# The gather step that brings expert outputs back into the `pair` tiles by indirect DMA before the combine

A Trainium2 kernel in raw Bass, reviewed for correctness before it was run.

## The reference

~~~python
import numpy as np
import jax
import jax.numpy as jnp
def _softmax(x, axis=-1):
    return jax.nn.softmax(x, axis=axis)
def _gelu(x):
    return jax.nn.gelu(x, approximate=True)
def _silu(x):
    return jax.nn.silu(x)
def _sigmoid(x):
    return jax.nn.sigmoid(x)
def _layernorm(x, axis=-1, eps=1e-05):
    m = jnp.mean(x, axis=axis, keepdims=True)
    v = jnp.var(x, axis=axis, keepdims=True)
    return (x - m) / jnp.sqrt(v + eps)
def _scatter_add(tgt, idx, src, axis=0):
    return tgt.at[idx].add(src)
def _segment_sum(src, seg, n):
    return jax.ops.segment_sum(src, seg, n)
kernel_name = 'mk_seq_preln_d1_jaxref_r4_335a24'
def setup_inputs(seed: int=0):
    np.random.seed(seed)
    _w = jnp.asarray
    def _L0_attn_setup():
        import jax, jax.numpy as jnp
        from jax import lax
        import numpy as np
        D_MODEL, D_STATE, D_CONV, EXPAND = (256, 16, 4, 2)
        D_INNER = EXPAND * D_MODEL
        DT_RANK = D_MODEL // 16
        B_SZ, L_SEQ = (2, 512)
        def _selective_scan(u, dt, A, Bm, Cm, Dvec):
            def step(h, inputs):
                u_t, dt_t, B_t, C_t = inputs
                dA = jnp.exp(dt_t[:, :, None] * A[None])
                dBu = (dt_t * u_t)[:, :, None] * B_t[:, None, :]
                h = dA * h + dBu
                y = jnp.einsum('bdn,bn->bd', h, C_t)
                return (h, y)
            xs = (u.transpose(1, 0, 2), dt.transpose(1, 0, 2), Bm.transpose(1, 0, 2), Cm.transpose(1, 0, 2))
            h0 = jnp.zeros((u.shape[0], u.shape[2], A.shape[1]), u.dtype)
            _, ys = lax.scan(step, h0, xs)
            return ys.transpose(1, 0, 2) + u * Dvec
        key = jax.random.key(seed)
        ks = jax.random.split(key, 8)
        x = jax.random.normal(ks[0], (B_SZ, L_SEQ, D_MODEL), jnp.float32)
        inp = {'x': x, 'ln_g': jnp.ones((D_MODEL,), jnp.float32), 'ln_b': jnp.zeros((D_MODEL,), jnp.float32), 'W_in': jax.random.normal(ks[1], (2 * D_INNER, D_MODEL), jnp.float32) / np.sqrt(D_MODEL), 'conv_w': jax.random.normal(ks[2], (D_INNER, D_CONV), jnp.float32) / np.sqrt(D_CONV), 'conv_b': jnp.zeros((D_INNER,), jnp.float32), 'W_xp': jax.random.normal(ks[3], (DT_RANK + 2 * D_STATE, D_INNER), jnp.float32) / np.sqrt(D_INNER), 'W_dt': jax.random.normal(ks[4], (D_INNER, DT_RANK), jnp.float32) / np.sqrt(DT_RANK), 'b_dt': jax.random.normal(ks[5], (D_INNER,), jnp.float32) * 0.1 - 4.0, 'A_log': jnp.broadcast_to(jnp.log(jnp.arange(1, D_STATE + 1, dtype=jnp.float32)), (D_INNER, D_STATE)).copy(), 'D': jnp.ones((D_INNER,), jnp.float32), 'W_out': jax.random.normal(ks[6], (D_MODEL, D_INNER), jnp.float32) / np.sqrt(D_INNER)}
        return inp
    _L0_attn_in = _L0_attn_setup()
    def _L0_ffn_setup():
        import jax, jax.numpy as jnp
        import numpy as np
        EMBED = 256
        NUM_EXPERTS = 8
        TOP_K = 2
        key = jax.random.key(seed)
        ks = jax.random.split(key, 6)
        scale = EMBED ** (-0.5)
        return {'x': jax.random.normal(ks[0], (4, 1024, EMBED), jnp.float32), 'router_w': jax.random.normal(ks[1], (EMBED, NUM_EXPERTS), jnp.float32) * scale, 'router_b': jnp.zeros((NUM_EXPERTS,), jnp.float32), 'we_gate': jax.random.normal(ks[2], (NUM_EXPERTS, EMBED, EMBED), jnp.float32) * scale, 'we_up': jax.random.normal(ks[3], (NUM_EXPERTS, EMBED, EMBED), jnp.float32) * scale, 'we_down': jax.random.normal(ks[4], (NUM_EXPERTS, EMBED, EMBED), jnp.float32) * scale}
    _L0_ffn_in = _L0_ffn_setup()
    _d = {'L0_attn_x': _L0_attn_in['x'], 'L0_attn_ln_g': _L0_attn_in['ln_g'], 'L0_attn_ln_b': _L0_attn_in['ln_b'], 'L0_attn_W_in': _L0_attn_in['W_in'], 'L0_attn_conv_w': _L0_attn_in['conv_w'], 'L0_attn_conv_b': _L0_attn_in['conv_b'], 'L0_attn_W_xp': _L0_attn_in['W_xp'], 'L0_attn_W_dt': _L0_attn_in['W_dt'], 'L0_attn_b_dt': _L0_attn_in['b_dt'], 'L0_attn_A_log': _L0_attn_in['A_log'], 'L0_attn_D': _L0_attn_in['D'], 'L0_attn_W_out': _L0_attn_in['W_out'], 'L0_ffn_router_w': _L0_ffn_in['router_w'], 'L0_ffn_router_b': _L0_ffn_in['router_b'], 'L0_ffn_we_gate': _L0_ffn_in['we_gate'], 'L0_ffn_we_up': _L0_ffn_in['we_up'], 'L0_ffn_we_down': _L0_ffn_in['we_down']}
    _x0 = _d['L0_attn_x']
    _d['L0_attn_x'] = jax.random.normal(jax.random.fold_in(jax.random.key(seed), 1), (8, 1024, 256), dtype=_x0.dtype)
    del _x0
    return _d
def reference(L0_attn_x, L0_attn_ln_g, L0_attn_ln_b, L0_attn_W_in, L0_attn_conv_w, L0_attn_conv_b, L0_attn_W_xp, L0_attn_W_dt, L0_attn_b_dt, L0_attn_A_log, L0_attn_D, L0_attn_W_out, L0_ffn_router_w, L0_ffn_router_b, L0_ffn_we_gate, L0_ffn_we_up, L0_ffn_we_down):
    def _L0_attn_ref(x, ln_g, ln_b, W_in, conv_w, conv_b, W_xp, W_dt, b_dt, A_log, D, W_out):
        import jax, jax.numpy as jnp
        from jax import lax
        import numpy as np
        D_MODEL, D_STATE, D_CONV, EXPAND = (256, 16, 4, 2)
        D_INNER = EXPAND * D_MODEL
        DT_RANK = D_MODEL // 16
        B_SZ, L_SEQ = (2, 512)
        def _selective_scan(u, dt, A, Bm, Cm, Dvec):
            def step(h, inputs):
                u_t, dt_t, B_t, C_t = inputs
                dA = jnp.exp(dt_t[:, :, None] * A[None])
                dBu = (dt_t * u_t)[:, :, None] * B_t[:, None, :]
                h = dA * h + dBu
                y = jnp.einsum('bdn,bn->bd', h, C_t)
                return (h, y)
            xs = (u.transpose(1, 0, 2), dt.transpose(1, 0, 2), Bm.transpose(1, 0, 2), Cm.transpose(1, 0, 2))
            h0 = jnp.zeros((u.shape[0], u.shape[2], A.shape[1]), u.dtype)
            _, ys = lax.scan(step, h0, xs)
            return ys.transpose(1, 0, 2) + u * Dvec
        d_inner, d_conv = conv_w.shape
        dt_rank = W_dt.shape[1]
        d_state = A_log.shape[1]
        mu = jnp.mean(x, axis=-1, keepdims=True)
        var = jnp.mean(jnp.square(x - mu), axis=-1, keepdims=True)
        xn = (x - mu) * lax.rsqrt(var + 1e-05) * ln_g + ln_b
        xz = jnp.einsum('bld,ed->ble', xn, W_in)
        u, z = jnp.split(xz, 2, axis=-1)
        u_c = lax.conv_general_dilated(u.transpose(0, 2, 1), conv_w[:, None, :], window_strides=(1,), padding=[(d_conv - 1, 0)], feature_group_count=d_inner)
        u_c = jax.nn.silu((u_c + conv_b[None, :, None]).transpose(0, 2, 1))
        x_dbl = jnp.einsum('bld,ed->ble', u_c, W_xp)
        dt, Bm, Cm = jnp.split(x_dbl, [dt_rank, dt_rank + d_state], axis=-1)
        dt = jax.nn.softplus(jnp.einsum('blr,dr->bld', dt, W_dt) + b_dt)
        A = -jnp.exp(A_log)
        y = _selective_scan(u_c, dt, A, Bm, Cm, D)
        y = y * jax.nn.silu(z)
        out = jnp.einsum('ble,de->bld', y, W_out)
        return x + out
    def _L0_ffn_ref(x, router_w, router_b, we_gate, we_up, we_down):
        import jax, jax.numpy as jnp
        import numpy as np
        EMBED = 256
        NUM_EXPERTS = 8
        TOP_K = 2
        x_shape = x.shape
        x_flat = x.reshape(-1, x_shape[-1])
        num_tokens = x_flat.shape[0]
        router_logits = x_flat @ router_w + router_b
        topk_weights, topk_indices = jax.lax.top_k(router_logits, k=TOP_K)
        topk_weights = jax.nn.softmax(topk_weights, axis=-1)
        token_idx_mesh = jnp.repeat(jnp.arange(num_tokens), TOP_K)
        expert_idx_mesh = topk_indices.reshape(-1)
        sort_permutation = jnp.argsort(expert_idx_mesh)
        sorted_expert_idx = expert_idx_mesh[sort_permutation]
        sorted_token_idx = token_idx_mesh[sort_permutation]
        group_sizes = jnp.bincount(sorted_expert_idx, length=NUM_EXPERTS)
        sorted_tokens = x_flat[sorted_token_idx]
        ff_gate = jax.lax.ragged_dot(sorted_tokens, we_gate, group_sizes)
        ff_up = jax.lax.ragged_dot(sorted_tokens, we_up, group_sizes)
        activated = jax.nn.silu(ff_gate) * ff_up
        ff_out = jax.lax.ragged_dot(activated, we_down, group_sizes)
        sorted_weights = topk_weights.reshape(-1)[sort_permutation]
        ff_out = ff_out * sorted_weights[:, None]
        output_flat = jnp.zeros_like(x_flat).at[sorted_token_idx].add(ff_out)
        return output_flat.reshape(x_shape)
    x = L0_attn_x
    x = x + _L0_attn_ref(_layernorm(x, axis=-1), L0_attn_ln_g, L0_attn_ln_b, L0_attn_W_in, L0_attn_conv_w, L0_attn_conv_b, L0_attn_W_xp, L0_attn_W_dt, L0_attn_b_dt, L0_attn_A_log, L0_attn_D, L0_attn_W_out)
    x = x + _L0_ffn_ref(_layernorm(x, axis=-1), L0_ffn_router_w, L0_ffn_router_b, L0_ffn_we_gate, L0_ffn_we_up, L0_ffn_we_down)
    return x
_drawn_inputs = setup_inputs
def setup_inputs(seed=0):
    import zlib
    import numpy as np
    out = dict(_drawn_inputs(seed))
    spreads = {'L0_attn_ln_g': (1.0, 0.2),
     'L0_attn_ln_b': (0.0, 0.1),
     'L0_attn_conv_b': (0.0, 0.1),
     'L0_attn_D': (1.0, 0.6),
     'L0_ffn_router_b': (0.0, 0.8)}
    factors = {'L0_attn_b_dt': 64.0,
     'L0_attn_W_xp': 8.0,
     'L0_attn_W_dt': 8.0,
     'L0_attn_A_log': 2.717,
     'L0_ffn_router_w': 8.0,
     'L0_ffn_we_gate': 8.0,
     'L0_ffn_we_up': 8.0,
     'L0_ffn_we_down': 8.0}
    for name, (base, spread) in spreads.items():
        noise = np.random.default_rng([zlib.crc32(name.encode()), seed]).standard_normal(out[name].shape)
        drawn = base * np.exp(spread * noise) if base else spread * noise
        out[name] = jnp.asarray(drawn.astype(out[name].dtype))
    for name, factor in factors.items():
        out[name] = (out[name] * factor).astype(out[name].dtype)
    return out
~~~

## The kernel before

This version passed the check below.

Parts that the change does not touch are left out, as marked.

~~~python
from contextlib import ExitStack
import numpy as np
import concourse.bass as bass
from concourse import mybir
F32 = mybir.dt.float32
U32 = mybir.dt.uint32
ALU = mybir.AluOpType
ACT = mybir.ActivationFunctionType
AX_X = mybir.AxisListType.X
P = 128
BATCH, SEQ, DM = 8, 1024, 256
DI, NS, TAPS, RANK = 512, 16, 4, 16
NE = 8
T = 512
NQ = BATCH * SEQ // T
QT = T // P
DC = DM // P
CC = DI // P
R = 4
G = NS // R
J = P // 32
UN = CC * G
EPS = 1e-5
PAIRS = 2
GROUPS = NQ // PAIRS
NT = QT * PAIRS
NK = 2 * NT + NE - 1
SLOTS = NK * P
STAGES = NK + 3
FIRST = -UN - 3
SCATTER = 7
LG, PL = 5, 8
# ... lines 33 to 41 left out
ALL = [Group(i) for i in range(GROUPS)]
TOTAL_SLOTS = ALL[-1].gather + NT + 3
# ... lines 44 to 49 left out
FRONT_RING = {0: ["X0", "X1", "U0"], 3: ["W0"], 4: ["U1"], 5: ["W1"], 6: ["U2", "U3"], 7: ["W2"], 8: ["W3"], 9: ["P0"],
              10: ["D0", "D1"], 11: ["Z0", "Z1"], 12: ["Z2"], 13: ["Z3"], 14: ["D2", "D3"]}
TAIL_RING = {1: ["O0"], 2: ["O1"], 4: ["F0", "F1"], 5: ["R0"], 6: ["K0"]}
# ... lines 53 to 62 left out
RING = [item for s in range(FIRST, TOTAL_SLOTS) for item in ring_in(s)]
MADE = {item: k + 1 for k, item in enumerate(RING)}
TAKEN = {item: sum(evictor(o) == evictor(item) for o in RING[:k + 1]) for k, item in enumerate(RING)}
def mamba_moe(nc, x, w_in, w_xp, w_dt, w_out, w_moe, chan, a_log, ln_gb, r_w, r_b, consts, out):
    with ExitStack() as ctx:
        def sb(name, shape, dt=F32):
            return ctx.enter_context(nc.sbuf_tensor(name, shape, dt))
        def ps(name, shape):
            return ctx.enter_context(nc.psum_tensor(name, shape, F32))
        def sem(name):
            return ctx.enter_context(nc.semaphore(name))
# ... lines 74 to 138 left out
        posf = sb("posf", [P, 2, NT])
        pos = sb("pos", [P, 2, 2, NT], U32)
        past = sb("past", [P, NK, NE])
        tef = sb("tef", [P, NK])
# ... lines 143 to 154 left out
        bc_d = nc.dram_tensor("bc_d", (2 * NS, T), F32, kind="Internal").ap()
        dt_d = nc.dram_tensor("dt_d", (2, 2, CC, P, T), F32, kind="Internal").ap()
        x2_d = nc.dram_tensor("x2_d", (NQ, P, QT, DM), F32, kind="Internal").ap()
        sorted_x = [nc.dram_tensor(f"sorted_x{i}", (SLOTS, DM), F32, kind="Internal").ap() for i in range(2)]
        sorted_y = [nc.dram_tensor(f"sorted_y{i}", (SLOTS, DM), F32, kind="Internal").ap() for i in range(2)]
# ... lines 160 to 224 left out
        s_xr = [sem(f"s_xr{i}") for i in range(2)]
        s_pair = [sem(f"s_pair{i}") for i in range(2)]
        s_mix = sem("s_mix")
        s_comb = sem("s_comb")
# ... lines 229 to 240 left out
        def _(sp):
# ... lines 242 to 289 left out
            def load_tile(g, k):
# ... lines 291 to 298 left out
                sp.dma_start(w_e[:, v % 2, 0:DC * 2 * DM],
                             w_moe[bass.ds(e, 1), :, 0:DC * 2 * DM].rearrange("a p n -> p (a n)")).then_inc(s_wgu[v % 2], 16)
            def load_down(g, k):
                v = g.tiles + k
                e = sp.value_load(te[0:1, g.b, k:k + 1], min_val=0, max_val=NE - 1)
                wait(sp, s_td, v - 1)
                sp.dma_start(w_e[:, v % 2, DC * 2 * DM:DC * 3 * DM],
                             w_moe[bass.ds(e, 1), :, DC * 2 * DM:DC * 3 * DM].rearrange("a p n -> p (a n)")).then_inc(s_wdn[v % 2], 16)
            def store_tile(g, k):
                sp.wait_ge(s_xy, g.stages + k + 4)
# ... lines 309 to 656 left out
        def _(dve):
# ... lines 658 to 671 left out
            def scan(u, j):
# ... lines 673 to 678 left out
                if j == 3 and not first:
                    dve.wait_ge(s_carry3, UN * (q // 2) + n + 1)
                return dve.tensor_tensor_scan(out_ap, dA[:, j, :], hs[:, u % 3, j, :], init, ALU.mult, ALU.add)
            def unit_first(u):
                q, n = u // UN, u % UN
# ... lines 684 to 693 left out
                q, n = u // UN, u % UN
                g = n % G
                scan(u, 3).then_inc(s_h3, 1)
                scan(u, 2).then_inc(s_scan, 1)
                dve.wait_ge(s_scan, 2 * u + 2)
                if q % 2 == 0:
                    dve.tensor_copy(carry[:, n, 2:3], dA[:, 2, T - 1:T]).then_inc(s_carry, 1)
                dve.tensor_tensor(hs[:, u % 3, 2], dA[:, 2], c_bc[:, g, :], ALU.mult).then_inc(s_m2, 1)
            def round_off(v):
                dve.wait_ge(s_s, v + 1)
                dve.scalar_tensor_tensor(t_s[:], t_s[:], 1.0, t_e[:], ALU.subtract, ALU.subtract).then_inc(s_t, 1)
            def gated(q, c):
                dve.wait_ge(s_ymm, UN * q + G * (c + 1))
                dve.wait_ge(s_sz, q + 1)
                dve.tensor_tensor(sz[:, q % 2, c, :], yps[:], sz[:, q % 2, c, :], ALU.mult).then_inc(s_yg, 1)
            def residual(q, a):
                dve.wait_ge(s_xs, q + 1)
                dve.wait_ge(s_ring, MADE[q, f"O{a}"])
                dst = xs[:, q % 3, 2 * a:2 * a + 2, :]
                dve.tensor_tensor(dst, ring[:, :].rearrange("p (i d) -> p i d", d=DM), dst, ALU.add).then_inc(s_rdve, 1)
            def route(q):
                count = [LG * q]
                def then(ins):
                    ins.then_inc(s_lg, 1)
                    count[0] += 1
                    dve.wait_ge(s_lg, count[0])
                at = QT * (q % PAIRS)
                dve.wait_ge(s_ract, TAKEN[q, "R0"])
                then(dve.tensor_tensor(lg[:], lgr[:].rearrange("p (i e) -> p i e", e=NE),
                                       rb_s[:].unsqueeze(1).to_broadcast([P, QT, NE]), ALU.add))
                for i in range(QT):
                    last = dve.max(mx[:, i, :], lg[:, i, :])
                then(last)
                dve.tensor_tensor(gap[:, at:at + QT, 0], mx[:, :, 1], mx[:, :, 0], ALU.subtract).then_inc(s_gap, 1)
                for i in range(QT):
                    last = dve.max_index(ix[:, i, :], mx[:, i, :], lg[:, i, :])
                then(last)
                then(dve.tensor_copy(ixf[:], ix[:, :, 0:2]))
                for i in range(QT):
                    for k in range(2):
                        last = dve.tensor_scalar(hot[:, k, at + i, :], iota, ixf[:, i, k:k + 1], None, ALU.is_equal)
                then(last)
                dve.tensor_tensor(hot[:, 2, at:at + QT], hot[:, 0, at:at + QT], hot[:, 1, at:at + QT], ALU.add).then_inc(s_hot, 1)
            def weights(g):
                count = [3 * g.i]
                def then(ins):
                    ins.then_inc(s_w12, 1)
                    count[0] += 1
                    dve.wait_ge(s_w12, count[0])
                dve.wait_ge(s_ge, g.i + 1)
                w = w12[:, g.b]
                then(dve.tensor_scalar(w[:, 1, :], gap[:, :, 1], 1.0, 2.0, ALU.add, ALU.mult))
                then(dve.reciprocal(w[:, 0, :], w[:, 1, :]))
                then(dve.tensor_tensor(w[:, 1, :], w[:, 0, :], gap[:, :, 1], ALU.mult))
            def place(g):
                count = [PL * g.i]
                def then(ins):
                    ins.then_inc(s_place, 1)
                    count[0] += 1
                    dve.wait_ge(s_place, count[0])
                dve.wait_ge(s_ract, TAKEN[g.last, "K0"])
                then(dve.tensor_tensor(fill[:], r5[:, NT, :].unsqueeze(2).to_broadcast([P, NE, NT]),
                                       fills.unsqueeze(1).to_broadcast([P, NE, NT]), ALU.is_gt))
                then(dve.tensor_reduce(ntile[:], fill[:], AX_X, ALU.add))
                then(dve.tensor_tensor_scan(end[:], ones_e, ntile[:], 0.0, ALU.mult, ALU.add))
                then(dve.tensor_tensor(start[:], end[:], ntile[:], ALU.subtract))
                then(dve.scalar_tensor_tensor(row[:], start[:].unsqueeze(1).to_broadcast([P, NT, NE]), float(P),
                                              r5[:, 0:NT, :], ALU.mult, ALU.add))
                then(dve.tensor_tensor(row2[:], hot[:, 0:2], row[:].unsqueeze(1).to_broadcast([P, 2, NT, NE]), ALU.mult))
                dve.tensor_tensor(past[:], end[:].unsqueeze(1).to_broadcast([P, NK, NE]),
                                  iota_k.unsqueeze(2).to_broadcast([P, NK, NE]), ALU.is_le).then_inc(s_past, 1)
                then(dve.tensor_reduce(posf[:], row2[:], AX_X, ALU.add))
                dve.tensor_copy(pos[:, g.b], posf[:]).then_inc(s_pos, 1)
                dve.wait_ge(s_past, g.i + 1)
                then(dve.tensor_reduce(tef[:], past[:], AX_X, ALU.add))
                dve.tensor_scalar(te[:, g.b, :], tef[:], float(NE - 1), None, ALU.min).then_inc(s_te, 1)
            def activate(g, k):
                v = g.tiles + k
                dve.wait_ge(s_tanh, v + 1)
                dve.scalar_tensor_tensor(th[:, v % 2], th[:, v % 2], 1.0, p_g[:, 0:DC, :], ALU.add, ALU.mult).then_inc(s_ga, 1)
                dve.wait_ge(s_ga, v + 1)
                wait(dve, s_td, v - 1)
                dve.tensor_tensor(hT[:, v % 2], th[:, v % 2], p_g[:, DC:2 * DC, :], ALU.mult).then_inc(s_h, 1)
            def combine(g, i):
                v = g.tokens + i
                dve.wait_ge(s_xr[v % 2], by_parity(v))
                dve.wait_ge(s_pair[v % 2], 2 * by_parity(v))
                x_i = xr[:, v % 2, :]
                dve.scalar_tensor_tensor(x_i, pair[:, v % 2, 0, :], w12[:, g.b, 0, i:i + 1], x_i, ALU.mult, ALU.add).then_inc(s_mix, 1)
                dve.wait_ge(s_mix, v + 1)
                dve.scalar_tensor_tensor(x_i, pair[:, v % 2, 1, :], w12[:, g.b, 1, i:i + 1], x_i, ALU.mult, ALU.add).then_inc(s_comb, 1)
            for s in range(FIRST, TOTAL_SLOTS):
                q, n = s // UN, s % UN
                unit = 0 <= s < UN * NQ
                tail = 0 <= q - 1 < NQ
                if unit:
                    unit_first(s)
                for g, at in moe_at(s):
                    if 0 <= at - 2 < NK:
                        activate(g, at - 2)
                if unit:
                    unit_last(s)
                if n in (11, 15) and 0 <= q + 1 < NQ:
                    round_off(2 * (q + 1) + (n == 15))
                if unit and n in (4, 8, 12):
                    gated(q, n // G - 1)
                if tail and n == 0:
                    gated(q - 1, CC - 1)
                if tail and n in (1, 2):
                    residual(q - 1, n - 1)
                if tail and n == 2:
                    moments(1, q - 1)
                if tail and n == 5:
                    route(q - 1)
                for g in ALL:
                    if s == g.scatter[0] - 1:
                        place(g)
                    if s == g.scatter[0] + 1:
                        weights(g)
                if n == 13 and 0 <= q + 2 < NQ:
                    moments(0, q + 2)
                for g, i in gathered(s - 1):
                    combine(g, i)
        @block.gpsimd
        def _(pool):
            pool.memset(xf[:, 0, 0, :], 0.0).then_inc(s_init, 1)
            pool.memset(xd[:], 0.0).then_inc(s_init, 1)
            pool.memset(nhalf[:], -0.5).then_inc(s_init, 1)
            pool.memset(eps[:], EPS).then_inc(s_init, 1)
            pool.memset(one[:], 1.0).then_inc(s_init, 1)
            pool.memset(mone[:], -1.0).then_inc(s_init, 1)
            pool.memset(zero3[:], 0.0).then_inc(s_init, 1)
            pool.wait_ge(s_init, 7)
            def deviation(k, q):
                count = [(9 if k == 0 else 3) * q]
                def col(i):
                    return rst[:, k, :, i]
                def then(dst, a, b, op):
                    pool.tensor_tensor(dst, a, b, op).then_inc(s_pow[k], 1)
                    count[0] += 1
                    pool.wait_ge(s_pow[k], count[0])
                pool.wait_ge(s_mv[k], q + 1)
                wait(pool, s_xs if k == 0 else s_xf, q)
                mean, var = mv[:, k, :, 0], mv[:, k, :, 1]
                then(col(0), var, eps[:], ALU.add)
                then(col(1), col(0), nhalf[:], ALU.pow)
                then(col(2), mean, col(1), ALU.mult)
                if k == 1:
                    pool.tensor_tensor(col(3), col(2), mone[:], ALU.mult).then_inc(s_rs[k], 1)
                    return
                then(col(9), col(2), mone[:], ALU.mult)
                then(col(8), col(1), one[:], ALU.add)
                then(col(4), col(1), col(1), ALU.mult)
                then(col(6), col(4), var, ALU.mult)
                then(col(10), col(6), eps[:], ALU.add)
                then(col(3), col(10), nhalf[:], ALU.pow)
                pool.tensor_tensor(col(5), col(1), col(3), ALU.mult)
                pool.tensor_tensor(col(7), col(9), col(3), ALU.mult).then_inc(s_rs[k], 1)
            def drive(u):
                q, n = u // UN, u % UN
                c, g = n // G, n % G
                pool.wait_ge(s_rdtu[c % 2], 64 * (2 * q + c // 2 + 1))
                pool.wait_ge(s_b[g], 64 * (q + 1))
                wait(pool, s_ymm, u - 2)
                for a in (0, 2):
                    pool.tensor_tensor(hs[:, u % 3, a:a + 2], rep_dtu[:, c % 2, a:a + 2],
                                       b_bc[:, g, :].unsqueeze(1).to_broadcast([P, 2, T]), ALU.mult).then_inc(s_dbu, 1)
            def weigh(u):
                q, n = u // UN, u % UN
                g = n % G
                pool.wait_ge(s_h3, u + 1)
                pool.wait_ge(s_c[g], 64 * (q + 1))
                if q % 2 == 0:
                    pool.tensor_copy(carry[:, n, 3:4], hs[:, u % 3, 3, T - 1:T]).then_inc(s_carry3, 1)
                    pool.wait_ge(s_carry3, UN * (q // 2) + n + 1)
                pool.tensor_tensor(hs[:, u % 3, 3], hs[:, u % 3, 3], c_bc[:, g, :], ALU.mult).then_inc(s_hp, 1)
            def dtu(q, h):
                v = 2 * q + h
                pool.wait_ge(s_l, v + 1)
                pool.wait_ge(s_t, v + 1)
                pool.tensor_tensor(dtub[:], dtub[:], t_s[:], ALU.subtract).then_inc(s_sp, 1)
                pool.wait_ge(s_sp, 2 * v + 1)
                pool.tensor_tensor(dtb[:], dtb[:], dtub[:], ALU.add).then_inc(s_sp, 1)
                pool.wait_ge(s_sp, 2 * v + 2)
                pool.wait_ge(s_uc, q + 1)
                pool.tensor_tensor(dtub[:], dtb[:], uc[:, q % 2, 2 * h:2 * h + 2, :], ALU.mult).then_inc(s_dt, 1)
            def scatter(g, i):
                pool.wait_ge(s_pos, g.i + 1)
                pool.sem_inc(s_free, 1)
                for k in range(2):
                    pool.indirect_dma_start(out=sorted_x[g.b], out_offset=bass.IndirectOffsetOnAxis(ap=pos[:, g.b, k, i:i + 1], axis=0),
                                            in_=xf[:, (g.first + i // QT) % 2, i % QT, :], in_offset=None).then_inc(s_sct, 16)
            def gather(g, i):
                v = g.tokens + i
                for b in range(2):
                    pool.wait_ge(s_ys[b], 16 * ((NK * (g.i + 1) + 1 - b) // 2))
                wait(pool, s_comb, v - 1)
                pool.sem_inc(s_free, 1)
                for k in range(2):
                    pool.indirect_dma_start(out=pair[:, v % 2, k, :], out_offset=None, in_=sorted_y[g.b],
                                            in_offset=bass.IndirectOffsetOnAxis(ap=pos[:, g.b, k, i:i + 1], axis=0)).then_inc(s_pair[v % 2], 16)
            for s in range(FIRST, TOTAL_SLOTS):
                q, n = s // UN, s % UN
                if n == 14 and 0 <= q + 2 < NQ:
                    deviation(0, q + 2)
                if n == 3 and 0 <= q - 1 < NQ:
                    deviation(1, q - 1)
                if 0 <= s + 1 < UN * NQ:
                    drive(s + 1)
                if 0 <= s < UN * NQ:
                    weigh(s)
                if n in (11, 15) and 0 <= q + 1 < NQ:
                    dtu(q + 1, int(n == 15))
                for g, i in scattered(s):
                    if s == g.scatter[0]:
                        pool.wait_ge(s_zero, 32)
                    scatter(g, i)
                for g, i in gathered(s):
                    gather(g, i)
def program(nc, args):
    mamba_moe(nc, *args)
def kernel(**inputs):
    import concourse.bacc as bacc
    from concourse.bass_utils import run_bass_kernel_spmd
    i = {k[3:]: np.asarray(v) for k, v in inputs.items()}
    def rows(a, k):
        return a.reshape(k, P, -1).transpose(1, 0, 2)
    def cols(a, k):
        return a.reshape(k, P).T
    w_dt = np.zeros((P, DI), np.float32)
    w_dt[:RANK] = i["attn_W_dt"].T
    chan = np.concatenate([rows(i["attn_conv_w"], CC)] + [cols(i[n], CC)[:, :, None] for n in
                          ("attn_conv_b", "attn_b_dt", "attn_D")], axis=2)
    a_log = i["attn_A_log"].reshape(CC, J, 32, G, R).transpose(4, 2, 0, 3, 1).reshape(P, UN, J)
    moe = np.concatenate(
        [np.concatenate([i["ffn_we_gate"], i["ffn_we_up"]], axis=2).reshape(NE, DC, P, 2 * DM).transpose(0, 2, 1, 3).reshape(NE, P, -1),
         i["ffn_we_down"].reshape(NE, DC, P, DM).transpose(0, 2, 1, 3).reshape(NE, P, -1)], axis=2)
    lane = np.arange(P)
    consts = np.concatenate([np.eye(P), lane[:, None] % 32 == np.arange(32)[None, :],
                             lane[:, None] < lane[None, :], np.ones((P, P)), np.tile(np.arange(NE), (P, 1)),
                             np.ones((P, NE)), np.tile(P * np.arange(NT), (P, 1)), np.tile(np.arange(NK), (P, 1))],
                            axis=1).astype(np.float32)
    arrays = {
        "x": i["attn_x"],
        "w_in": rows(i["attn_W_in"].T, DC),
        "w_xp": rows(i["attn_W_xp"].T, CC),
        "w_dt": w_dt,
        "w_out": rows(i["attn_W_out"].T, CC),
        "w_moe": moe,
        "chan": chan,
        "a_log": a_log,
        "ln_gb": np.stack([cols(i["attn_ln_g"], DC), cols(i["attn_ln_b"], DC)], axis=1),
        "r_w": rows(i["ffn_router_w"], DC),
        "r_b": np.broadcast_to(i["ffn_router_b"], (P, NE)),
        "consts": consts,
    }
    arrays = {k: np.ascontiguousarray(v) for k, v in arrays.items()}
    nc = bacc.Bacc("TRN2", target_bir_lowering=False, num_devices=1)
    args = [nc.dram_tensor(f"in_{k}", a.shape, mybir.dt.from_np(a.dtype), kind="ExternalInput").ap()
            for k, a in arrays.items()]
    args.append(nc.dram_tensor("out_0", (BATCH, SEQ, DM), F32, kind="ExternalOutput").ap())
    order = ["x", "w_in", "w_xp", "w_dt", "w_out", "w_moe", "chan", "a_log", "ln_gb", "r_w", "r_b", "consts"]
    assert list(arrays) == order
    program(nc, args)
    r = run_bass_kernel_spmd(nc, [{f"in_{k}": a for k, a in arrays.items()}], core_ids=[0])
    return r.results[0]["out_0"]
~~~

## The change

After the expert tiles have been stored to `sorted_y`, the Pool queue fetches, for each 128-token tile, the two expert output rows of every token. It uses two indirect DMAs indexed by `pos`, and this version issues them with an add as their compute operation. The rows land in a double-buffered `pair` tile. VectorE then weights the rows with `w12` and adds them to the residual `xr`.

~~~diff
--- before.py
+++ after.py
@@ -890,9 +890,9 @@
                 wait(pool, s_comb, v - 1)
                 pool.sem_inc(s_free, 1)
                 for k in range(2):
                     pool.indirect_dma_start(out=pair[:, v % 2, k, :], out_offset=None, in_=sorted_y[g.b],
-                                            in_offset=bass.IndirectOffsetOnAxis(ap=pos[:, g.b, k, i:i + 1], axis=0)).then_inc(s_pair[v % 2], 16)
+                                            in_offset=bass.IndirectOffsetOnAxis(ap=pos[:, g.b, k, i:i + 1], axis=0), compute_op=ALU.add).then_inc(s_pair[v % 2], 16)
             for s in range(FIRST, TOTAL_SLOTS):
                 q, n = s // UN, s % UN
                 if n == 14 and 0 <= q + 2 < NQ:
                     deviation(0, q + 2)
~~~

## The check

The check is the build for the chip, then a run in the instruction-level simulator with its race detector on. The run must end, and the outputs must be finite and agree with the reference within bounds. The ways it can end:

A. it passes
B. a data race: two accesses to the same memory (SBUF, PSUM or DRAM) that nothing orders, a PSUM bank conflict among them
C. a semaphore race: a wait that different increments can meet, or an increment or clear that is not ordered with a wait and can change what the wait sees
D. deadlock or hang: instructions wait on each other for ever, whether the build finds the cycle, the simulator stops, or the run times out
E. NaN or inf turns up in an output or on the way
F. wrong values: finite, but they differ from the reference by more than the check allows
G. a read of memory that was never written or still holds another tile's data, or an access out of bounds
H. the build refuses the kernel: no space, an operand or instruction that the hardware rules do not allow, or a check of the builder such as low-precision accumulation
I. the chip stops the program with an error

## The review, before the run

The edit gives both gathers in `gather` the argument `compute_op=ALU.add`. The DMA no longer overwrites `pair[:, v % 2, k, :]`. It reads that destination, adds the gathered row and writes back, so what matters is what `pair` holds when each gather starts.

**Contents of `pair` before the first use.** The Pool prologue clears or fills `xf[:, 0, 0, :]`, `xd`, `nhalf`, `eps`, `one`, `mone` and `zero3`, and then runs `pool.wait_ge(s_init, 7)`. Seven memsets match seven increments, and `pair` is not among them. In the shown code the gathers are the only writers of `pair`, and `combine` only reads it. Under the plain copy no clear was needed, because each gather overwrote every element. Some lines are left out, but the earlier version had no reason to clear `pair` there.

At v = 0 the destination `pair[:, 0, 0:2, :]` has therefore never been written, and at v = 1 the same holds for `pair[:, 1]`. The simulator fills such memory with NaN, and NaN plus any row is NaN. `combine` then computes `pair * w12 + x_i` into `xr`, so the first two token tiles become NaN in every column.

**Contents on reuse.** There are GROUPS = 8 groups of NT = 8 token tiles, so v runs from 0 to 63 and each half of `pair` is used 32 times. Nothing clears a half between v and v + 2. NaN in a half stays NaN through all 32 uses, so the whole output is affected. Had the memory started at zero, v = 2 would hold the rows of v = 0 plus its own, and the last use would sum 32 gathers. That would be finite but badly wrong. Neither case can pass.

**Ordering on `pair`.** The accumulate adds a read of the destination by the DMA.
- `wait(pool, s_comb, v - 1)` holds gather v until `combine` v − 2 has finished its second operation on the same half.
- That `combine` had itself waited on `s_pair[v % 2]` for both of its DMAs. The read-modify-write of v therefore follows the earlier DMA's completion.
- The two DMAs of one trip write different k slices, so neither can lose the other's addition.

No data race is introduced.

**Semaphore counts.** Each trip still gives `s_pair[v % 2]` two increments of 16, against the wait `2 * by_parity(v)`. `s_free`, `s_comb` and `s_mix` are unchanged, so neither a deadlock nor a semaphore race follows.

**Source and indices.** `gather` waits on both `s_ys` parities for all NK tiles of the group. `pos[:, g.b, k, i:i + 1]` is the same index that the scatter used. Shapes and bounds are as in the version that passed.

**Build rules.** The Trainium skill page "DMA: Bandwidth & Descriptors" ties accumulate during DMA to the GpSimd queue, and it describes accumulates whose bytes lie in SBUF. This DMA is on Pool, and source and destination are both fp32, so no cast is mixed in. Some risk remains that the builder rejects an add together with `in_offset`, since the page does not name an accumulating gather.

**Numerics elsewhere.** Softmax weights, routing and expert tiles are untouched.

The place that deserves the least trust is the accumulate into `pair[:, v % 2, k, :]` at v = 0 and v = 1. The root cause is a read of unwritten memory. Because the simulator marks such bytes with NaN, the likely first report is a non-finite value, though it may be reported as an uninitialised read.

A: 2%
B: 3%
C: 1%
D: 1%
E: 56%
F: 13%
G: 16%
H: 7%
I: 1%

Forecast: E.

## The result

The version read memory that it had not written, or went out of bounds.

~~~text
RuntimeError: Attempt to read data for sbuf tensor pair (id: 68) accessed memory that's uninitialized
~~~

## Why

The fault is the argument `compute_op=ALU.add` that the change puts on both indirect DMAs in `gather`. It turns `out=pair[:, v % 2, k, :]` from a destination that is only written into one that is read first. The Trainium skill page "DMA: Bandwidth & Descriptors" says that an accumulating DMA reads its destination and writes it later.

Nothing in the printed code gives `pair` a value before that read. The Pool prologue fills `xf[:, 0, 0, :]`, `xd`, `nhalf`, `eps`, `one`, `mone` and `zero3`, then waits with `pool.wait_ge(s_init, 7)`. Seven fills match seven increments, and none is for `pair`. The gathers are the only printed writers of `pair`, and `combine` only reads it. While the gather was a plain copy this was sound, because each gather put a fresh row in its slice before `combine` looked at it.

The order of events is short. The first gather into a half waits for `s_ys` and then issues its DMA for k = 0. That DMA must fetch the old bytes of its slice in order to add to them. They have never been written, so the simulator stops with "Attempt to read data for sbuf tensor pair (id: 68) accessed memory that's uninitialized".

The message names the tensor but not the instruction. The accumulating DMA is the only reader that the change adds. The other reader, `combine`, is unchanged and still waits for `2 * by_parity(v)` on `s_pair`, and it ran without complaint in the version that passed.

The smallest repair is to remove `compute_op=ALU.add`. That gives back exactly the kernel before, which passed the same check. It cures the fault, because the DMA no longer reads its destination.

A single memset of `pair` in the prologue would only silence this error, not make the values right (not run). The halves are used in turn and nothing clears them between v and v + 2. The second use of a half would add its rows to those of the first, and `combine` would weight the sum. To keep the add, each half would have to be zeroed before every use: for example after `wait(pool, s_comb, v - 1)` lets it go, and with a semaphore wait or an explicit drain between the zeroing and the DMA (not run).

The semaphore traffic has nothing to do with the fault. `s_free`, `s_comb` and `s_mix` are untouched, and each trip still issues two increments of 16 on `s_pair[v % 2]`.

The message does not say which slice was read first. The run ended before it could show the sums that later uses of a half would have given.

## On a chip

Yes, it would do harm: the skill page on DMA says the accumulate reads its destination, so whatever the SBUF bytes of `pair` held would be added to the first rows, and by the code each later use of a half would add to the rows left there. The result would be wrong values, with nothing shown to suggest that the chip would raise an error. This rests on that page and on the code; no chip run is shown.

## The review in hindsight

The review named the cause exactly. It said that the DMA now "reads that destination, adds the gathered row and writes back", and it counted the seven memsets to show that `pair` was not among them. It also said: "The root cause is a read of unwritten memory."

It nevertheless chose E and gave G only 16%. The step that went wrong is "Because the simulator marks such bytes with NaN, the likely first report is a non-finite value". That took it as likely that the accumulate's own read of its destination would pass unchecked, although the same sentence allowed that it "may be reported as an uninitialised read".

The order in the code spoke for the other letter. The read of `pair` happens inside the DMA, before the sum that uses it exists. A check on the read itself can fire there, ahead of any check on a computed value. Having found that the first faulty event was a read of unwritten bytes, the review had reason to put the weight on the letter for that event.

Its other findings fit the run: no race and no deadlock was reported before the run stopped, and the add on an indirect gather got past the build.

## What to carry to other kernels

When a DMA changes from a copy to an accumulate, its destination becomes an input: look for the line that gives the destination a known value before every use, not only the first. A buffer that needed no clearing under plain copies needs a known starting value under accumulation, and a rotating buffer whose turns are independent needs it again on each turn. When the first faulty event is a read of unwritten memory, give weight to a report at that read: in this run it came there and not at a later non-finite value.
